# A change to a kernel

A Trainium2 kernel in raw Bass. Each change is traced through the code before it is run; then its result is given, and at the end why.

## The inputs

From the reference program:

~~~python
kernel_name = 'mk_early_fusion_d2_tok_img512_r4_0c64f0'
~~~

The reference program's inputs, by name, type and shape:

~~~text
x: float32 [64, 3, 176, 208]
txt: float32 [64, 128, 128]
L0_tok_W: float32 [128, 768]
L0_tok_b: float32 [128]
L0_tok_cls_token: float32 [1, 1, 128]
L0_tok_pos_emb: float32 [1, 144, 1]
L0_attn_Wq: float32 [128, 128]
L0_attn_bq: float32 [128]
L0_attn_Wk: float32 [128, 128]
L0_attn_bk: float32 [128]
L0_attn_Wv: float32 [128, 128]
L0_attn_bv: float32 [128]
L0_attn_Wo: float32 [128, 128]
L0_attn_bo: float32 [128]
L0_attn_gamma: float32 [128]
L0_attn_beta: float32 [128]
L0_ffn_Wr: float32 [8, 128]
L0_ffn_br: float32 [8]
L0_ffn_W1: float32 [8, 128, 256]
L0_ffn_b1: float32 [8, 256]
L0_ffn_W2: float32 [8, 256, 128]
L0_ffn_b2: float32 [8, 128]
L1_attn_Wq: float32 [128, 128]
L1_attn_Wk: float32 [128, 128]
L1_attn_Wv: float32 [128, 128]
L1_attn_Wg: float32 [128, 8]
L1_attn_Wo: float32 [128, 128]
L1_attn_bo: float32 [128]
L1_ffn_Wg: float32 [128, 16]
L1_ffn_bg: float32 [16]
L1_ffn_We: float32 [16, 128, 128]
L1_ffn_be: float32 [16, 128]
~~~

## The kernel

This version passes the check below. Parts that the changes do not touch are left out, as marked.

~~~python
import concourse.bass as bass
from concourse import mybir
from contextlib import ExitStack
B = 64
D = 128
PATCHES = 143
LX = PATCHES + 1
TXT = 128
L = LX + TXT
KC = 768 // 128
H = 8
DH = D // H
T = L // H
HALF = L // 2
E1 = 8
HID = 256
E2 = 16
PHI = 2 * DH
FK = H * PHI
FW = 3 * FK + D
RT = -(-L // 3)
TILES = ((0, 0), (1, RT), (2, L - RT))
KT = ((0, RT), (RT, RT), (2 * RT, L - 2 * RT))
SUB = 32
# ... lines 25 to 31 stand in the diff
    def __init__(self, eng, s, per_round):
        self.eng, self.s, self.per_round, self.n, self.r = eng, s, per_round, 0, 0
    def start(self, r):
        self.n, self.r = 0, r
    def link(self, ins):
        self.n += 1
        ins.then_inc(self.s, 1)
        self.eng.wait_ge(self.s, self.r * self.per_round + self.n)
    def end(self):
        assert self.n == self.per_round, (self.n, self.per_round)
def known(b, least):
    return not isinstance(b, int) or b >= least
def images(nc, x, txt, tok_w, pos, vecs, wqkv, wo, wr, br, w1, w2, b2, wp, ident, tri, expert_rows, h2_d, feat_d):
# ... lines 45 to 47 left out
    AX = mybir.AxisListType
    ctx = ExitStack()
    with ctx:
# ... lines 51 to 61 left out
        w2_s = sb("w2_s", [128, E1, 2, D])
        b2_s = sb("b2_s", [E1, D])
        wp_s = sb("wp_s", [128, 3 * D + H])
        ident_s = sb("ident_s", [128, 128])
# ... lines 66 to 72 left out
        def vec(name):
            i = VECS.index(name)
            return vec_s[:, i:i + 1]
# ... lines 76 to 84 left out
        qkd = sb("qkd", [DH + 1, 3, H, L])
        vaug = sb("vaug", [RT, H, 3, DH + 1])
        nmx = sb("nmx", [RT, 2, 3])
# ... lines 88 to 104 left out
        gl = sb("gl", [128, 2, 2, L])
        hs = sb("hs", [128, 2, 2, L])
        h2 = sb("h2", [128, L])
        x3 = sb("x3", [128, L])
        relu = sb("relu", [RT, 3, 2, H, PHI])
        prod = sb("prod", [RT, 3, 2 * H, PHI])
        fsum = sb("fsum", [RT, 3, 2 * H])
        val = sb("val", [RT, 3, H, DH])
        bta = sb("bta", [RT, 3, H])
        feat = sb("feat", [RT, 3, FW])
        P = ctx.enter_context(nc.psum_tensor("P1", [128, 8, 512], f32))
# ... lines 116 to 136 left out
        v_tr = sem("v_tr")
        vaug_ready = sem("vaug_ready")
        s_mm = sem("s_mm")
        max_ready = sem("max_ready")
        max_tr = sem("max_tr")
        max_row = sem("max_row")
# ... lines 143 to 160 left out
        up_mm = sem("up_mm")
        gelu_done = sem("gelu_done")
        bc_mm = sem("bc_mm")
        hs_ready = sem("hs_ready")
        down_mm = sem("down_mm")
        h2_ready = sem("h2_ready")
        h2_stored = sem("h2_stored")
        proj_mm = sem("proj_mm")
        proj_out = sem("proj_out")
        feat_ready = sem("feat_ready")
        feat_stored = sem("feat_stored")
        router_step = sem("router_step")
        feature_step = sem("feature_step")
        class Norm:
            def __init__(self, name, half):
# ... lines 176 to 183 left out
                self.bc_mm = sem(name + "_bc_mm")
                self.ready = sem(name + "_ready")
        ln1, lny, ln2, ln3 = Norm("ln1", 0), Norm("lny", 1), Norm("ln2", 1), Norm("ln3", 0)
        loads = [(tokw_s, tok_w), (vec_s, vecs), (wqkv_s, wqkv), (wo_s, wo), (wr_s, wr), (br_s, br), (w1_s, w1),
                 (w2_s, w2), (b2_s, b2), (wp_s, wp), (ident_s, ident), (tri_s, tri), (erow_s, expert_rows),
                 (pos_s, pos)]
# ... lines 190 to 204 stand in the diff
                return b if isinstance(b, int) else sp.snap(b)
            def load_x(b):
                sp.dma_start(xb[:, :, :], x[bass.ds(b, 1)].rearrange("o p c n -> p (o c) n")).then_inc(x_in, 16)
            def load_txt(b, p):
                sp.dma_start(h0[:, p, LX:L], txt[bass.ds(b, 1)].rearrange("o p n -> p (o n)")).then_inc(txt_in, 16)
            def relayout(a, s):
                for j in range(H):
                    sp.dma_start(qkd[1:DH + 1, a, :, j * T:(j + 1) * T],
# ... lines 213 to 220 stand in the diff
                    if start and known(i, 1):
                        if tail:
                            sp.wait_ge(h1_ready, i)
                        load_txt(ahead, 1 - p)
                    if heads:
                        if tail and not start:
                            sp.wait_ge(h1_ready, i)
                        sp.wait_ge(ctx_out, (i + 1) * H)
                        sp.dma_start(ctx_d.rearrange("j d n -> d j n"), ctxu[:, :, :]).then_inc(ctx_stored, 16)
# ... lines 230 to 235 stand in the diff
                        sp.wait_ge(v_out, i + 2)
                        sp.dma_start(qkv_d.rearrange("j d n -> (j d) n"),
                                     qkvT[:, :, :].rearrange("p a n -> p (a n)")).then_inc(qkv_stored, 16)
                        sp.wait_ge(qkv_stored, (i + 2) * 16)
# ... lines 240 to 251 stand in the diff
                          .then_inc(h2_stored, 16)
            for dst, src in loads:
                sp.dma_start(dst[:], src).then_inc(consts_in, 16)
# ... lines 255 to 268 left out
            sp.wait_ge(h2_stored, B * 16)
            sp.wait_ge(feat_stored, B * 48)
        @block.tensor
        def _(pe):
            mm = nc.tensor.matmul
            def mean(n, src):
                mm(P[:, 6, 0:L], mean_w[:, :], src, start=True, stop=True).then_inc(n.mean_mm, 1)
# ... lines 276 to 280 left out
            def spread(n, b):
                pe.wait_ge(n.diag_ready, b + 1)
                for t, s in TILES:
                    last = mm(P[:, 7, s:s + RT], ones_s[0:RT, :], diag[:, n.half, t, :], start=True, stop=True)
                last.then_inc(n.bc_mm, 1)
            def begin(k, b, p):
                if k == 0:
                    pe.wait_ge(x_in, (b + 1) * 16)
                    for c in range(KC):
                        last = mm(P[:, 6, 0:PATCHES], tokw_s[:, c, :], xb[:, c, :], start=(c == 0), stop=(c == KC - 1))
                    last.then_inc(tok_mm, 1)
                elif k == 1:
                    pe.wait_ge(h0_ready, b + 1)
                    pe.wait_ge(txt_in, (b + 1) * 16)
# ... lines 295 to 353 stand in the diff
                    last.then_inc(comb_tr, 1)
            def scores(b, h):
                for a in range(2):
                    for t, (k0, nk) in enumerate(KT):
                        last = mm(P[0:nk, a, t * HALF:(t + 1) * HALF], qkd[:, 0, h, k0:k0 + nk],
                                  qkd[:, 1, h, a * HALF:(a + 1) * HALF], start=True, stop=True)
                last.then_inc(s_mm, 1)
            def shifted(b, h):
                pe.wait_ge(max_row, b * H + h + 1)
                if h:
                    pe.wait_ge(probs, b * H + h)
                for a in range(2):
                    for t, (k0, nk) in enumerate(KT):
                        last = mm(P[0:nk, 2 + a, t * HALF:(t + 1) * HALF], qkd[:, 1, h, k0:k0 + nk],
                                  qkd[:, 0, h, a * HALF:(a + 1) * HALF], start=True, stop=True)
                last.then_inc(st_mm, 1)
            def values(b, h):
                pe.wait_ge(probs, b * H + h + 1)
                if h:
                    pe.wait_ge(ctx_out, b * H + h)
                for t, (k0, nk) in enumerate(KT):
                    last = mm(P[0:DH + 1, 4, 0:L], vaug[0:nk, h, t, :], pT[0:nk, h % 2, t, :],
                              start=(t == 0), stop=(t == 2))
                last.then_inc(pv_mm, 1)
            def up(b, e):
                if e >= 2:
                    pe.wait_ge(gelu_done, b * 2 * E1 + 2 * (e - 1))
                for k in range(2):
# ... lines 382 to 390 stand in the diff
                        pe.wait_ge(k_in, (i + 1) * 16 * H)
                        pe.wait_ge(v_in, (i + 1) * 16 * H)
                        if known(i, 2):
                            pe.wait_ge(h2_ready, i - 1)
                        scores(i, 0)
                        for h in range(H):
                            for t, (k0, nk) in enumerate(KT):
                                c = (h * 3 + t) * (DH + 1)
# ... lines 399 to 423 stand in the diff
                        values(i, H - 1)
                    if experts:
                        up(i - 1, 0)
                        pe.wait_ge(combT_ready, i)
                        if heads:
                            pe.wait_ge(ctx_out, (i + 1) * H)
                        mm(P[:, 5, 0:L], b2_s[:, :], combT[:, :], start=True, stop=False)
                    for e in range(E1):
# ... lines 432 to 455 stand in the diff
        @block.gpsimd
        def _(pool):
            pool.memset(zero_row[:, :], 0.0).then_inc(zeros_set, 1)
            pool.memset(qkd[0:1, 0, :, :], 0.0).then_inc(row_cleared, 1)
            pool.wait_ge(zeros_set, 1)
            zeros = zero_row[:, :].unsqueeze(1).to_broadcast([1, H, L])
            with pool.Fori(0, B - 1) as b:
                pool.wait_ge(st_mm, (b + 1) * H)
                nc.gpsimd.tensor_tensor(qkd[0:1, 0, :, :], zeros, zeros, ALU.add).then_inc(row_cleared, 1)
        @block.scalar
        def _(act):
            A = nc.scalar.activation
            def squares(n, b):
                act.wait_ge(n.centred, b + 1)
                A(sq[:, n.half, :], xc[:, n.half, :], ACT.Square).then_inc(n.squared, 1)
            def deviation(n, b):
                act.wait_ge(n.var_mm, b + 1)
                A(sd[:, n.half, :], P[0:RT, 7, 0:3], ACT.Sqrt, bias=eps_s[0:RT, :]).then_inc(n.sd_ready, 1)
            def begin(k, b):
                if k == 1:
# ... lines 476 to 487 stand in the diff
                act.wait_ge(proj_mm, b * 3 + t + 1)
                src = P[0:RT, 6 + t % 2, :]
                kq = src[:, 0:2 * D].rearrange("p (a h d) -> p a h d", a=2, h=H)
# ... lines 491 to 525 stand in the diff
                act.wait_ge(pv_mm, b * H + h + 1)
                if h == 0 and known(b, 1):
# ... lines 528 to 544 stand in the diff
                              P[0:RT, 2:4, 0:3 * HALF].rearrange("p a (t c) -> p a t c", t=3),
                              ACT.Exp, scale=DH ** -0.5).then_inc(probs, 1)
                        if tail:
# ... lines 548 to 561 stand in the diff
                            if project:
# ... lines 563 to 569 stand in the diff
        def _(dve):
            V = nc.vector
            mid = Chain(dve, router_step, ROUTER_STEPS)
            mem = Chain(dve, feature_step, FEATURE_STEPS)
            def centre(n, src, b):
                dve.wait_ge(n.mean_mm, b + 1)
                V.tensor_tensor(xc[:, n.half, :], src, P[:, 6, 0:L], ALU.subtract).then_inc(n.centred, 1)
            def invert(n, b):
                dve.wait_ge(n.sd_ready, b + 1)
                V.reciprocal(rstd[:, n.half, :], sd[:, n.half, :]).then_inc(n.rstd_ready, 1)
                dve.wait_ge(n.rstd_ready, b + 1)
                V.tensor_tensor(diag[:, n.half, :, :], ident_s[0:RT, 0:RT].unsqueeze(1).to_broadcast([RT, 3, RT]),
                                rstd[:, n.half, :].unsqueeze(2).to_broadcast([RT, 3, RT]), ALU.mult)\
                 .then_inc(n.diag_ready, 1)
            def scaled(n, dst, b):
                dve.wait_ge(n.bc_mm, b + 1)
                V.tensor_tensor(dst, xc[:, n.half, :], P[:, 7, 0:L], ALU.mult).then_inc(n.ready, 1)
            def begin(k, b, p):
                if k == 0:
                    dve.wait_ge(tok_mm, b + 1)
                    V.tensor_tensor(h0[:, p, 1:LX], P[:, 6, 0:PATCHES], pos_s[:, 1:LX], ALU.add).then_inc(h0_ready, 1)
                elif k == 1:
# ... lines 592 to 636 stand in the diff
            def middle(k, b, p):
                if k == 0:
                    mid.start(b)
                    dve.wait_ge(den_in, (b + 1) * 16)
                    mid.link(V.reciprocal(den[:, :], den[:, :]))
                    dve.wait_ge(cfm_in, (b + 1) * 16)
                    V.tensor_tensor(cfm[:, :], cfm[:, :], den[:, :], ALU.mult).then_inc(cfm_ready, 1)
                elif k == 1:
                    dve.wait_ge(wo_mm, b + 1)
                    V.scalar_tensor_tensor(y1[:, :], P[:, 6, 0:L], vec("bo"), xn1[:, p, :], ALU.add, ALU.add)\
                     .then_inc(y1_ready, 1)
# ... lines 648 to 675 stand in the diff
                    mid.link(V.tensor_tensor(ex[:, :, :], ex[:, :, :], r8[:, :].unsqueeze(2).to_broadcast([RT, 3, E1]),
                                             ALU.mult))
                    mine = ex[:, :, :].unsqueeze(3).to_broadcast([RT, 3, E1, E1])
                    other = ex[:, :, :].unsqueeze(2).to_broadcast([RT, 3, E1, E1])
                    mid.link(V.tensor_tensor(cmp1[:, :, :, :], other, mine, ALU.is_gt))
                    mid.link(V.tensor_tensor(cmp2[:, :, :, :], other, mine, ALU.is_equal))
                    mid.link(V.tensor_tensor(cmp2[:, :, :, :], cmp2[:, :, :, :],
                                             tri_s[0:RT, :, :].unsqueeze(1).to_broadcast([RT, 3, E1, E1]), ALU.mult))
                    mid.link(V.tensor_tensor(cmp1[:, :, :, :], cmp1[:, :, :, :], cmp2[:, :, :, :], ALU.add))
                    mid.link(V.tensor_reduce(rank[:, :, :], cmp1[:, :, :, :], AX.X, ALU.add))
# ... lines 686 to 723 stand in the diff
                            dve.wait_ge(h2_stored, (i - 1) * 16)
                        V.tensor_tensor(h2[:, :], h1[:, :], P[:, 5, 0:L], ALU.add).then_inc(h2_ready, 1)
            V.memset(mean_w[:, :], 1.0 / D).then_inc(consts_set, 1)
            V.memset(ones_s[:, :], 1.0).then_inc(consts_set, 1)
            V.memset(eps_s[:, :], 1e-5).then_inc(consts_set, 1)
            V.memset(qkd[0:1, 1:3, :, :], 1.0).then_inc(consts_set, 1)
            V.memset(P[:, :, :], 0.0).then_inc(consts_set, 1)
            dve.wait_ge(consts_in, 16 * len(loads))
            dve.wait_ge(consts_set, 5)
            V.tensor_scalar(pos_s[:, 1:LX], pos_s[:, 1:LX], vec("tok_b"), None, ALU.add).then_inc(pos_ready, 1)
            V.tensor_scalar(h0[:, :, 0:1], pos_s[:, 0:1].unsqueeze(1).to_broadcast([128, 2, 1]), vec("cls"), None,
# ... lines 735 to 741 stand in the diff
    f32 = mybir.dt.float32
    ALU = mybir.AluOpType
    ACT = mybir.ActivationFunctionType
    NSUB = -(-L // SUB)
    LAST = (L - SUB) // 2
    ctx = ExitStack()
    with ctx:
# ... lines 749 to 753 left out
        eye_s = sb("eye_s", [128, SUB, 4, SUB])
        mask_s = sb("mask_s", [128, B])
# ... lines 756 to 767 left out
        P = ctx.enter_context(nc.psum_tensor("P2", [128, 8, 512], f32))
# ... lines 769 to 800 left out
        def _(sp):
            def at(b):
                return b if isinstance(b, int) else sp.snap(b)
            def sub(n, p0):
                quads = [at(p0 + 4 * c) for c in range(QUADS)]
                for c in range(QUADS):
                    if c >= 2 or known(n, 1):
                        sp.wait_ge(kqt_ready, n * PAIRS + 4 * (c - 1))
                    for k in range(2):
                        sp.dma_start(kin[B * k:B * k + B, c % 2, :, :],
                                     feat_v[k][:, bass.ds(quads[c], 4), 0:3 * FK]).then_inc(k_loaded[c % 2], 16)
                if known(n, 1):
                    sp.wait_ge(r2_ready, n * QUADS)
                for k in range(2):
                    sp.dma_start(vin[B * k:B * k + B, :, :],
                                 feat_v[k][:, bass.ds(quads[0], PAIRS), 3 * FK:FW]).then_inc(v_loaded, 16)
# ... lines 817 to 829 left out
        def _(pe):
            mm = nc.tensor.matmul
# ... lines 832 to 950 left out
        def _(act):
            A = nc.scalar.activation
            def sub(n):
# ... lines 954 to 968 left out
                for i in range(0, 2 * NT, 2):
                    act.wait_ge(low_tr, n * 2 * NT + i + 1)
                    A(low[:, 4 * (i // 2):4 * (i // 2) + 4, 0:3:2, :],
                      P[:, 4 + i % 4, :].rearrange("p (t k s) -> p t k s", t=4, k=2)[:, :, :, 0:SUB],
                      ACT.Copy, scale=-1.0).then_inc(low_even, 1)
                for i in range(0, NT, 2):
                    act.wait_ge(inv_tr, n * NT + i + 1)
                    A(invT[:, :, 4 * i:4 * i + 4].rearrange("p q t -> p t q"),
                      P[:, 4 + i % 4, :].rearrange("p (t q) -> p t q", t=4), ACT.Copy).then_inc(invT_even, 1)
                def take_u1(c):
                    act.wait_ge(u1_mm, n * QUADS + c + 1)
                    A(u1[:, c % 2, :, :].rearrange("p a n -> p (a n)"), P[:, c % 2, :], ACT.Copy).then_inc(u1_ready, 1)
                def take_u2(c):
                    act.wait_ge(u2_mm, n * QUADS + c + 1)
                    A(u2[:, c % 2, :, :].rearrange("p a n -> p (a n)"), P[:, c % 2, :], ACT.Copy).then_inc(u2_ready, 1)
# ... lines 984 to 993 left out
        def _(dve):
            V = nc.vector
            chain = Chain(dve, solve_step, SOLVE_STEPS)
            def sub(n):
# ... lines 998 to 1006 left out
                for i in range(1, 2 * NT, 2):
                    dve.wait_ge(low_tr, n * 2 * NT + i + 1)
                    V.tensor_scalar(low[:, 4 * (i // 2):4 * (i // 2) + 4, 1:4:2, :],
                                    P[:, 4 + i % 4, :].rearrange("p (t k s) -> p t k s", t=4, k=2)[:, :, :, SUB:B],
                                    -1.0, None, ALU.mult).then_inc(low_odd, 1)
# ... lines 1012 to 1014 left out
                for s in range(SUB - 1):
# ... lines 1016 to 1019 left out
                    ins = V.tensor_tensor(inv[:, below, :, 0:s + 1], inv[:, below, :, 0:s + 1],
# ... lines 1021 to 1050 left out
def experts_out(nc, read_d, h2_d, vecs, wo1, wg, bg, we, be, ident, expert_numbers, out):
# ... lines 1052 to 1055 left out
    AX = mybir.AxisListType
    R = B // GRP
    ctx = ExitStack()
    with ctx:
# ... lines 1060 to 1096 left out
        P = ctx.enter_context(nc.psum_tensor("P3", [128, 8, 512], f32))
# ... lines 1098 to 1131 left out
        def _(sp):
            def at(b):
                return b if isinstance(b, int) else sp.snap(b)
# ... lines 1135 to 1139 left out
            def load_h2(first):
                sp.dma_start(h2[:, :, :], h2_d[bass.ds(first, GRP)].rearrange("o p n -> p o n")).then_inc(h2_in, 16)
# ... lines 1142 to 1145 left out
            for dst, src in loads:
                sp.dma_start(dst[:], src).then_inc(consts3_in, 16)
# ... lines 1148 to 1160 left out
        def _(pe):
            mm = nc.tensor.matmul
            def group(r):
# ... lines 1164 to 1170 left out
                for u in range(GRP):
                    pe.wait_ge(rf_ready, r * GRP + u + 1)
                    mm(P[:, 2 * u, 0:L], wo1_s[:, :], rf[:, u, :], start=True, stop=True).then_inc(wo1_mm, 1)
                for u in range(GRP):
                    pe.wait_ge(h3_ready, r * GRP + u + 1)
                    mm(P[:, 2 * u, 0:L], mean3[:, :], h3[:, u, :], start=True, stop=True).then_inc(mean_mm, 1)
# ... lines 1177 to 1191 left out
                mm(P[:, 3, 0:GRP], ones3[0:1, :], gate[:, :], start=True, stop=True).then_inc(gate_mm, 1)
                for u in range(GRP):
                    pe.wait_ge(wsel_ready, r * GRP + u + 1)
                    mm(P[:, 2 * u, 0:L], wsel[:, u, :], x4[:, u, :], start=True, stop=True).then_inc(y_mm, 1)
# ... lines 1196 to 1201 left out
        def _(act):
            A = nc.scalar.activation
            def group(r):
                for u in range(GRP):
                    act.wait_ge(read_tr, r * GRP + u + 1)
                    A(rf[:, u, :], P[:, 2 * u, 0:L], ACT.Copy).then_inc(rf_ready, 1)
                for u in range(GRP):
                    act.wait_ge(centred, r * GRP + u + 1)
                    A(sq[:, u, :], xc[:, u, :], ACT.Square).then_inc(squared, 1)
                for u in range(GRP):
                    act.wait_ge(var_mm, r * GRP + u + 1)
                    A(sd[:, u, :], P[0:RT, 2 * u + 1, 0:3], ACT.Sqrt, bias=eps3[0:RT, :]).then_inc(sd_ready, 1)
                act.wait_ge(sc_ready, r + 1)
                A(sc[:, :, :], sc[:, :, :], ACT.Exp).then_inc(sc_exp, 1)
                act.wait_ge(gate_mm, r + 1)
                A(gcol[:, :], P[:, 3, 0:GRP], ACT.Copy).then_inc(gcol_ready, 1)
                for u in range(GRP):
                    e = act.value_load(best[0:1, u:u + 1], min_val=0, max_val=E2 - 1)
                    act.wait_ge(gcol_ready, r + 1)
                    A(wsel[:, u, :], we_s[:, bass.ds(e * D, D)], ACT.Copy, scale=gcol[:, u:u + 1]).then_inc(wsel_ready, 1)
                    A(bsel[:, u:u + 1], be_s[:, bass.ds(e, 1)], ACT.Copy, scale=gcol[:, u:u + 1]).then_inc(bsel_ready, 1)
# ... lines 1223 to 1228 left out
        def _(dve):
            V = nc.vector
            chain = Chain(dve, gate_step, GATE_STEPS)
            def group(r):
# ... lines 1233 to 1242 left out
                for u in range(GRP):
                    dve.wait_ge(sd_ready, r * GRP + u + 1)
                    V.reciprocal(rstd[:, u, :], sd[:, u, :]).then_inc(rstd_ready, 1)
# ... lines 1246 to 1249 left out
                for u in range(GRP):
                    dve.wait_ge(spread_mm, r * GRP + u + 1)
                    V.tensor_tensor(x4[:, u, :], xc[:, u, :], P[:, 2 * u + 1, 0:L], ALU.mult).then_inc(x4_ready, 1)
                dve.wait_ge(x4_ready, (r + 1) * GRP)
                V.tensor_reduce(msum[:, :], x4[:, :, :], AX.X, ALU.add).then_inc(msum_ready, GRP)
# ... lines 1255 to 1281 left out
            V.memset(mean3[:, :], 1.0 / D).then_inc(consts3_set, 1)
# ... lines 1283 to 1288 left out
def early_fusion(nc, x, txt, tok_w, pos, vecs, wqkv, wo, wr, br, w1, w2, b2, wp, wo1, wg, bg, we, be,
# ... lines 1290 to 1292 left out
    feat_d = nc.dram_tensor("feat_d", [B, L, FW], f32).ap()
# ... lines 1294 to 1344 left out
~~~

## The check

Each version is built for the chip and then run in the instruction-level simulator with its race detector on. The run must end, and the outputs must be finite and agree with the reference within bounds. A version can fail by a data race, a semaphore race, a deadlock, NaN or inf, wrong values, a read of memory that it has not written, or a refusal by the build. The simulator fills memory that was never written with NaN and refuses most reads of bytes that still belong to an earlier tile.

## Change 1, to the kernel above

~~~diff
--- before.py
+++ after.py
@@ -25,7 +25,7 @@
 PAIRS = 16
 QUADS = PAIRS // 4
 GRP = 4
-ROUTER_STEPS, FEATURE_STEPS, SOLVE_STEPS, GATE_STEPS = 11, 10, 2 * (SUB - 1), 10
+ROUTER_STEPS, FEATURE_STEPS, SOLVE_STEPS, GATE_STEPS = 11, 11, 2 * (SUB - 1), 10
 VECS = ("tok_b", "cls", "bq", "bk", "bv", "bo", "gamma", "beta", "bo1") + tuple(f"b1_{i}" for i in range(2 * E1))
 NV = len(VECS)
 class Chain:
@@ -190,15 +190,18 @@
         NSET = 6
         block = ctx.enter_context(nc.Block())
         def schedule(round_):
-            round_(0, 0, tail=False, experts=False, project=False)
-            round_(1, 1, project=False)
-            round_(2, 0)
-            with round_.eng.Fori(3, B - 2, 2) as i:
+            round_(0, 0, with_features=False, tail=False, experts=False, project=False)
+            round_(1, 1, with_features=False, project=False)
+            round_(2, 0, with_features=False)
+            round_(3, 1)
+            round_(4, 0)
+            with round_.eng.Fori(5, B - 2, 2) as i:
                 round_(i, 1)
                 round_(i + 1, 0)
             round_(B - 1, 1, start=False)
             round_(B, 0, heads=False, start=False)
             round_(B + 1, 1, heads=False, start=False, tail=False, experts=False)
+            round_(B + 2, 0, heads=False, start=False, tail=False, experts=False, project=False)
         @block.sync
         def _(sp):
             def at(b):
@@ -213,8 +216,9 @@
                                  qkv_d[j, :, a * L:(a + 1) * L].rearrange("d (h t) -> d h t", h=H)).then_inc(s, 16)
             class Round:
                 eng = sp
-                def __call__(self, i, p, heads=True, tail=True, experts=True, start=True, project=True):
-                    ahead, behind, last = at(i + 1), at(i - 1), at(i - 2)
+                def __call__(self, i, p, with_features=True, heads=True, tail=True, experts=True, start=True,
+                             project=True):
+                    ahead, behind, last = at(i + 1), at(i - 1), at(i - 3)
                     if start:
                         sp.wait_ge(tok_mm, i + 1)
                         load_x(ahead)
@@ -230,6 +234,12 @@
                         sp.wait_ge(ctx_stored, (i + 1) * 16)
                         sp.dma_start(cfm[:, :], ctx_d[:, 1:DH + 1, :]).then_inc(cfm_in, 16)
                         sp.dma_start(den[:, :], ctx_d[:, 0:1, :].to_broadcast([H, DH, L])).then_inc(den_in, 16)
+                    if with_features:
+                        sp.wait_ge(feat_ready, i - 2)
+                        for t, s in TILES:
+                            r = 2 * RT - s if t == 2 else 0
+                            sp.dma_start(feat_d[bass.ds(last, 1), s + r:s + RT, :].rearrange("o p n -> (o p) n"),
+                                         feat[r:RT, t, :]).then_inc(feat_stored, 16)
                     if start:
                         sp.wait_ge(q_out, i + 2)
                         sp.wait_ge(k_out, i + 2)
@@ -240,12 +250,6 @@
                         relayout(0, q_in)
                         relayout(1, k_in)
                         relayout(2, v_in)
-                    if project:
-                        sp.wait_ge(feat_ready, i - 1)
-                        for t, s in TILES:
-                            r = 2 * RT - s if t == 2 else 0
-                            sp.dma_start(feat_d[bass.ds(last, 1), s + r:s + RT, :].rearrange("o p n -> (o p) n"),
-                                         feat[r:RT, t, :]).then_inc(feat_stored, 16)
                     if experts:
                         sp.wait_ge(h2_ready, i)
                         sp.dma_start(h2_d[bass.ds(behind, 1)].rearrange("o p n -> p (o n)"), h2[:, :])\
@@ -295,59 +299,63 @@
                     mean(ln1, h0[:, p, :])
                 elif k == 2:
                     variance(ln1, b)
-                elif k == 3:
+                elif k == 4:
                     spread(ln1, b)
-                elif k == 4:
+                elif k == 5:
                     pe.wait_ge(ln1.ready, b + 1)
                     mm(P[:, 6, 0:L], wqkv_s[:, 0, :], xn1[:, p, :], start=True, stop=True).then_inc(q_mm, 1)
                     mm(P[:, 7, 0:L], wqkv_s[:, 1, :], xn1[:, p, :], start=True, stop=True).then_inc(k_mm, 1)
-                elif k == 5:
+                elif k == 6:
                     pe.wait_ge(q_out, b + 1)
                     mm(P[:, 6, 0:L], wqkv_s[:, 2, :], xn1[:, p, :], start=True, stop=True).then_inc(v_mm, 1)
             def finish(k, b, after_begin):
-                if k == 6:
+                if k == 7:
                     pe.wait_ge(h2_ready, b + 1)
                     if after_begin:
                         pe.wait_ge(v_out, b + 4)
+                    else:
+                        pe.wait_ge(proj_out, b * 3)
                     mean(ln3, h2[:, :])
-                elif k == 7:
+                elif k == 8:
                     if after_begin:
                         pe.wait_ge(k_out, b + 4)
                     variance(ln3, b)
-                elif k == 8:
+                elif k == 10:
                     spread(ln3, b)
-                elif k == 9:
+                elif k == 11:
                     pe.wait_ge(ln3.ready, b + 1)
                     for t in range(2):
                         mm(P[0:RT, 6 + t, 0:3 * D + H], x3[:, t * RT:(t + 1) * RT], wp_s[:, :],
                            start=True, stop=True).then_inc(proj_mm, 1)
-                elif k == 10:
+                elif k == 12:
                     pe.wait_ge(proj_out, b * 3 + 1)
                     mm(P[0:RT, 6, 0:3 * D + H], x3[:, L - RT:L], wp_s[:, :], start=True, stop=True).then_inc(proj_mm, 1)
             def middle(k, b):
                 if k == 1:
                     pe.wait_ge(cfm_ready, b + 1)
+                    if known(b, 2):
+                        pe.wait_ge(proj_out, (b - 1) * 3)
                     mm(P[:, 6, 0:L], wo_s[:, :], cfm[:, :], start=True, stop=True).then_inc(wo_mm, 1)
                 elif k == 2:
                     pe.wait_ge(y1_ready, b + 1)
                     mean(lny, y1[:, :])
                 elif k == 3:
                     variance(lny, b)
-                elif k == 4:
+                elif k == 5:
                     spread(lny, b)
-                elif k == 6:
+                elif k == 8:
                     pe.wait_ge(h1_ready, b + 1)
                     mean(ln2, h1[:, :])
-                elif k == 7:
+                elif k == 9:
                     variance(ln2, b)
-                elif k == 8:
+                elif k == 11:
                     spread(ln2, b)
-                elif k == 9:
+                elif k == 12:
                     pe.wait_ge(ln2.ready, b + 1)
                     for t, s in TILES:
                         last = mm(P[0:RT, 7, t * E1:(t + 1) * E1], x2[:, s:s + RT], wr_s[:, :], start=True, stop=True)
                     last.then_inc(router_mm, 1)
-                elif k == 12:
+                elif k == 15:
                     pe.wait_ge(comb_ready, b + 1)
                     for t, s in TILES:
                         last = nc.tensor.transpose(P[0:E1, 6, s:s + RT], comb[:, t, :], ident_s[0:RT, 0:RT])
@@ -382,9 +390,23 @@
                     last = mm(P[:, 2 * (e % 2) + k, 0:L], w1_s[:, e, k * D:(k + 1) * D], x2[:, :],
                               start=True, stop=True)
                 last.then_inc(up_mm, 1)
+            def down(b, e):
+                pe.wait_ge(hs_ready, b * E1 + e + 1)
+                for k in range(2):
+                    last = mm(P[:, 5, 0:L], w2_s[:, e, k, :], hs[:, e % 2, k, :],
+                              start=False, stop=(e == E1 - 1 and k == 1))
+                last.then_inc(down_mm, 1)
+            def maxima(b, h):
+                pe.wait_ge(max_ready, b * H + h + 1)
+                if h:
+                    pe.wait_ge(max_row, b * H + h)
+                for t, (k0, nk) in enumerate(KT):
+                    last = nc.tensor.transpose(P[0:1, 5, k0:k0 + nk], nmx[0:nk, h % 2, t:t + 1], ident_s[0:nk, 0:nk])
+                last.then_inc(max_tr, 1)
             class Round:
                 eng = pe
-                def __call__(self, i, p, heads=True, tail=True, experts=True, start=True, project=True):
+                def __call__(self, i, p, with_features=True, heads=True, tail=True, experts=True, start=True,
+                             project=True):
                     if heads:
                         pe.wait_ge(row_cleared, i + 1)
                         pe.wait_ge(q_in, (i + 1) * 16 * H)
@@ -399,25 +421,19 @@
                                 last = nc.tensor.transpose(P[0:nk, 5, c:c + DH + 1], qkd[:, 2, h, k0:k0 + nk],
                                                            ident_s[0:DH + 1, 0:DH + 1])
                         last.then_inc(v_tr, 1)
+                        pe.wait_ge(vaug_ready, i + 1)
+                        maxima(i, 0)
                     for h in range(H):
-                        if heads:
-                            pe.wait_ge(max_ready, i * H + h + 1)
-                            if h == 0:
-                                pe.wait_ge(vaug_ready, i + 1)
-                            else:
-                                pe.wait_ge(max_row, i * H + h)
-                            for t, (k0, nk) in enumerate(KT):
-                                last = nc.tensor.transpose(P[0:1, 5, k0:k0 + nk], nmx[0:nk, h % 2, t:t + 1],
-                                                           ident_s[0:nk, 0:nk])
-                            last.then_inc(max_tr, 1)
-                            if h:
-                                values(i, h - 1)
+                        if heads and h + 1 < H:
+                            scores(i, h + 1)
+                        if heads and h:
+                            values(i, h - 1)
                         if tail:
                             middle(2 * h, i - 1)
+                        if heads and h + 1 < H:
+                            maxima(i, h + 1)
                         if heads:
                             shifted(i, h)
-                            if h + 1 < H:
-                                scores(i, h + 1)
                         if tail:
                             middle(2 * h + 1, i - 1)
                     if heads:
@@ -432,24 +448,19 @@
                         if experts:
                             if e + 1 < E1:
                                 up(i - 1, e + 1)
+                            if e:
+                                down(i - 1, e - 1)
                             mm(P[:, 4, 0:L], erow_s[:, e, :], combT[:, :], start=True, stop=True).then_inc(bc_mm, 1)
-                        if start:
-                            begin(2 * e, i + 1, 1 - p)
-                        if project:
-                            finish(2 * e, i - 2, start)
-                        if experts:
-                            pe.wait_ge(hs_ready, (i - 1) * E1 + e + 1)
-                            for k in range(2):
-                                last = mm(P[:, 5, 0:L], w2_s[:, e, k, :], hs[:, e % 2, k, :],
-                                          start=False, stop=(e == E1 - 1 and k == 1))
-                            last.then_inc(down_mm, 1)
-                        if start:
-                            begin(2 * e + 1, i + 1, 1 - p)
-                        if project:
-                            finish(2 * e + 1, i - 2, start)
+                        for k in (2 * e, 2 * e + 1):
+                            if start:
+                                begin(k, i + 1, 1 - p)
+                            if project:
+                                finish(k, i - 2, start)
+                    if experts:
+                        down(i - 1, E1 - 1)
             pe.wait_ge(consts_in, 16 * len(loads))
             pe.wait_ge(consts_set, NSET)
-            for k in range(6):
+            for k in range(7):
                 begin(k, 0, 0)
             pe.wait_ge(v_out, 1)
             schedule(Round())
@@ -476,12 +487,12 @@
                     squares(ln1, b)
                 elif k == 2:
                     deviation(ln1, b)
-                elif k == 4:
+                elif k == 5:
                     act.wait_ge(q_mm, b + 1)
                     A(qkvT[:, 0, :], P[:, 6, 0:L], ACT.Identity, bias=vec("bq")).then_inc(q_out, 1)
                     act.wait_ge(k_mm, b + 1)
                     A(qkvT[:, 1, :], P[:, 7, 0:L], ACT.Identity, bias=vec("bk")).then_inc(k_out, 1)
-                elif k == 5:
+                elif k == 6:
                     act.wait_ge(v_mm, b + 1)
                     A(qkvT[:, 2, :], P[:, 6, 0:L], ACT.Identity, bias=vec("bv")).then_inc(v_out, 1)
             def take(b, t):
@@ -491,35 +502,35 @@
                 A(relu[:, t, :, :, 0:DH], kq, ACT.Relu)
                 A(relu[:, t, :, :, DH:PHI], kq, ACT.Relu, scale=-1.0)
                 A(val[:, t, :, :], src[:, 2 * D:3 * D].rearrange("p (h d) -> p h d", h=H), ACT.Copy)
-                A(bta[:, t, :], src[:, 3 * D:3 * D + H], ACT.Exp, scale=-1.0).then_inc(proj_out, 1)
+                A(bta[:, t, :], src[:, 3 * D:3 * D + H], ACT.Tanh, scale=0.5).then_inc(proj_out, 1)
             def finish(k, b):
-                if k == 6:
+                if k == 7:
                     squares(ln3, b)
-                elif k == 7:
+                elif k == 8:
                     deviation(ln3, b)
-                elif k == 9:
+                elif k == 11:
                     if known(b, 1):
                         act.wait_ge(feat_ready, b)
                     take(b, 0)
                     take(b, 1)
-                elif k == 10:
+                elif k == 12:
                     take(b, 2)
             def middle(k, b):
                 if k == 2:
                     squares(lny, b)
                 elif k == 3:
                     deviation(lny, b)
-                elif k == 4:
+                elif k == 5:
                     act.wait_ge(lny.ready, b + 1)
                     A(z2[:, :], z1[:, :], ACT.Identity, bias=vec("beta"), scale=vec("gamma")).then_inc(z2_ready, 1)
-                elif k == 6:
+                elif k == 8:
                     squares(ln2, b)
-                elif k == 7:
+                elif k == 9:
                     deviation(ln2, b)
-                elif k == 10:
+                elif k == 13:
                     act.wait_ge(lg_ready, b + 1)
                     A(ex[:, :, :], lg[:, :, :], ACT.Exp).then_inc(ex_ready, 1)
-                elif k == 12:
+                elif k == 15:
                     act.wait_ge(comb_tr, b + 1)
                     A(combT[:, :], P[0:E1, 6, 0:L], ACT.Copy).then_inc(combT_ready, 1)
             def context(b, h):
@@ -528,17 +539,29 @@
                     act.wait_ge(ctx_stored, b * 16)
                 A(ctxu[:, :, h * T:(h + 1) * T], P[0:DH + 1, 4, 0:L].rearrange("p (j t) -> p j t", j=H),
                   ACT.Copy).then_inc(ctx_out, 1)
+            def row(b, h):
+                act.wait_ge(max_tr, b * H + h + 1)
+                A(qkd[0:1, 0, h, :], P[0:1, 5, 0:L], ACT.Copy).then_inc(max_row, 1)
+            def gelu(b, e):
+                act.wait_ge(up_mm, b * E1 + e + 1)
+                if e >= 2:
+                    act.wait_ge(hs_ready, b * E1 + e - 1)
+                for k in range(2):
+                    A(gl[:, e % 2, k, :], P[:, 2 * (e % 2) + k, 0:L], ACT.Gelu,
+                      bias=vec(f"b1_{2 * e + k}")).then_inc(gelu_done, 1)
             class Round:
                 eng = act
-                def __call__(self, i, p, heads=True, tail=True, experts=True, start=True, project=True):
+                def __call__(self, i, p, with_features=True, heads=True, tail=True, experts=True, start=True,
+                             project=True):
+                    if heads:
+                        row(i, 0)
                     for h in range(H):
-                        if heads:
-                            act.wait_ge(max_tr, i * H + h + 1)
-                            A(qkd[0:1, 0, h, :], P[0:1, 5, 0:L], ACT.Copy).then_inc(max_row, 1)
-                            if h:
-                                context(i, h - 1)
+                        if heads and h:
+                            context(i, h - 1)
                         if tail:
                             middle(2 * h, i - 1)
+                        if heads and h + 1 < H:
+                            row(i, h + 1)
                         if heads:
                             act.wait_ge(st_mm, i * H + h + 1)
                             A(pT[:, h % 2, :, :].rearrange("p t (a c) -> p a t c", a=2),
@@ -548,14 +571,11 @@
                             middle(2 * h + 1, i - 1)
                     if heads:
                         context(i, H - 1)
+                    if experts:
+                        gelu(i - 1, 0)
                     for e in range(E1):
-                        if experts:
-                            act.wait_ge(up_mm, (i - 1) * E1 + e + 1)
-                            if e >= 2:
-                                act.wait_ge(hs_ready, (i - 1) * E1 + e - 1)
-                            for k in range(2):
-                                A(gl[:, e % 2, k, :], P[:, 2 * (e % 2) + k, 0:L], ACT.Gelu,
-                                  bias=vec(f"b1_{2 * e + k}")).then_inc(gelu_done, 1)
+                        if experts and e + 1 < E1:
+                            gelu(i - 1, e + 1)
                         for k in (2 * e, 2 * e + 1):
                             if start:
                                 begin(k, i + 1)
@@ -563,7 +583,7 @@
                                 finish(k, i - 2)
             act.wait_ge(consts_in, 16 * len(loads))
             act.wait_ge(consts_set, NSET)
-            for k in range(6):
+            for k in range(7):
                 begin(k, 0)
             schedule(Round())
         @block.vector
@@ -592,45 +612,50 @@
                     dve.wait_ge(h0_ready, b + 1)
                     dve.wait_ge(txt_in, (b + 1) * 16)
                     centre(ln1, h0[:, p, :], b)
-                elif k == 2:
+                elif k == 3:
                     invert(ln1, b)
-                elif k == 3:
+                elif k == 4:
                     scaled(ln1, xn1[:, p, :], b)
             def finish(k, b):
-                if k == 6:
+                if k == 7:
                     dve.wait_ge(h2_ready, b + 1)
                     centre(ln3, h2[:, :], b)
-                elif k == 7:
+                elif k == 9:
                     invert(ln3, b)
-                elif k == 8:
+                elif k == 10:
                     scaled(ln3, x3[:, :], b)
-                elif k == 11:
+            def features(k, b):
+                r = relu[:, :, :, :, :].rearrange("p t a h f -> p t (a h) f")
+                g = bta[:, :, :].unsqueeze(3)
+                if k == 1:
                     mem.start(b)
                     dve.wait_ge(proj_out, (b + 1) * 3)
-                    r = relu[:, :, :, :, :].rearrange("p t a h f -> p t (a h) f")
-                    mem.link(V.tensor_tensor(prod[:, :, :, 1:PHI], r[:, :, :, 1:PHI], r[:, :, :, 0:PHI - 1], ALU.mult))
                     mem.link(V.tensor_tensor(prod[:, :, :, 0:1], r[:, :, :, 0:1], r[:, :, :, PHI - 1:PHI], ALU.mult))
-                elif k == 12:
-                    mem.link(V.tensor_reduce(fsum[:, :, :], prod[:, :, :, :], AX.X, ALU.add))
+                elif k in (2, 4):
+                    q = slice((k // 2 - 1) * H, k // 2 * H)
+                    mem.link(V.tensor_tensor(prod[:, :, q, 1:PHI], r[:, :, q, 1:PHI], r[:, :, q, 0:PHI - 1], ALU.mult))
+                elif k in (6, 7):
+                    q = slice((k - 6) * H, (k - 5) * H)
+                    mem.link(V.tensor_reduce(fsum[:, :, q], prod[:, :, q, :], AX.X, ALU.add))
+                elif k == 8:
                     mem.link(V.tensor_scalar(fsum[:, :, :], fsum[:, :, :], 1e-6, None, ALU.add))
                     mem.link(V.reciprocal(fsum[:, :, :], fsum[:, :, :]))
-                    mem.link(V.tensor_scalar(bta[:, :, :], bta[:, :, :], 1.0, None, ALU.add))
-                    mem.link(V.reciprocal(bta[:, :, :], bta[:, :, :]))
+                    mem.link(V.tensor_scalar(bta[:, :, :], bta[:, :, :], 0.5, 0.5, ALU.mult, ALU.add))
                     if known(b, 1):
                         dve.wait_ge(feat_stored, b * 48)
-                elif k in (13, 14):
-                    a = k - 13
+                elif k in (9, 10):
+                    a = k - 9
                     c = 2 * FK * a
                     f = V.tensor_tensor(feat[:, :, c:c + FK].rearrange("p t (h f) -> p t h f", h=H),
                                         prod[:, :, a * H:(a + 1) * H, :],
                                         fsum[:, :, a * H:(a + 1) * H].unsqueeze(3).to_broadcast([RT, 3, H, PHI]),
                                         ALU.mult)
                     mem.link(f)
-                elif k == 15:
-                    g = bta[:, :, :].unsqueeze(3)
+                elif k == 12:
                     mem.link(V.tensor_tensor(feat[:, :, FK:2 * FK].rearrange("p t (h f) -> p t h f", h=H),
                                              feat[:, :, 0:FK].rearrange("p t (h f) -> p t h f", h=H),
                                              g.to_broadcast([RT, 3, H, PHI]), ALU.mult))
+                elif k == 13:
                     V.tensor_tensor(feat[:, :, 3 * FK:FW].rearrange("p t (h f) -> p t h f", h=H),
                                     val[:, :, :, :], g.to_broadcast([RT, 3, H, DH]), ALU.mult).then_inc(feat_ready, 1)
                     mem.end()
@@ -648,28 +673,28 @@
                 elif k == 2:
                     dve.wait_ge(y1_ready, b + 1)
                     centre(lny, y1[:, :], b)
-                elif k == 3:
+                elif k == 4:
                     invert(lny, b)
-                elif k == 4:
+                elif k == 5:
                     scaled(lny, z1[:, :], b)
-                elif k == 5:
+                elif k == 6:
                     dve.wait_ge(z2_ready, b + 1)
                     V.tensor_tensor(h1[:, :], h0[:, p, :], z2[:, :], ALU.add).then_inc(h1_ready, 1)
-                elif k == 6:
+                elif k == 8:
                     dve.wait_ge(h1_ready, b + 1)
                     centre(ln2, h1[:, :], b)
-                elif k == 7:
+                elif k == 10:
                     invert(ln2, b)
-                elif k == 8:
+                elif k == 11:
                     scaled(ln2, x2[:, :], b)
-                elif k == 9:
+                elif k == 12:
                     dve.wait_ge(router_mm, b + 1)
                     mid.link(V.tensor_tensor(lg[:, :, :], P[0:RT, 7, 0:3 * E1].rearrange("p (t e) -> p t e", t=3),
                                              br_s[0:RT, :].unsqueeze(1).to_broadcast([RT, 3, E1]), ALU.add))
                     mid.link(V.tensor_reduce(r8[:, :], lg[:, :, :], AX.X, ALU.max))
                     V.tensor_tensor(lg[:, :, :], lg[:, :, :], r8[:, :].unsqueeze(2).to_broadcast([RT, 3, E1]),
                                     ALU.subtract).then_inc(lg_ready, 1)
-                elif k == 11:
+                elif k == 14:
                     dve.wait_ge(ex_ready, b + 1)
                     mid.link(V.tensor_reduce(r8[:, :], ex[:, :, :], AX.X, ALU.add))
                     mid.link(V.reciprocal(r8[:, :], r8[:, :]))
@@ -686,38 +711,43 @@
                     V.scalar_tensor_tensor(comb[:, :, :], rank[:, :, :], 2.0, ex[:, :, :], ALU.is_lt, ALU.mult)\
                      .then_inc(comb_ready, 1)
                     mid.end()
+            def maximum(b, h):
+                dve.wait_ge(s_mm, b * H + h + 1)
+                if h >= 2:
+                    dve.wait_ge(max_tr, b * H + h - 1)
+                V.tensor_reduce(nmx[:, h % 2, :], P[0:RT, 0:2, 0:3 * HALF].rearrange("p a (t c) -> p t a c", t=3),
+                                AX.XY, ALU.max, negate=True).then_inc(max_ready, 1)
             class Round:
                 eng = dve
-                def __call__(self, i, p, heads=True, tail=True, experts=True, start=True, project=True):
+                def __call__(self, i, p, with_features=True, heads=True, tail=True, experts=True, start=True,
+                             project=True):
+                    if heads:
+                        maximum(i, 0)
+                        dve.wait_ge(v_tr, i + 1)
+                        V.tensor_copy(vaug[:, :, :, :], P[0:RT, 5, 0:H * 3 * (DH + 1)].rearrange(
+                            "p (h t d) -> p h t d", h=H, t=3)).then_inc(vaug_ready, 1)
                     for h in range(H):
-                        if heads:
-                            dve.wait_ge(s_mm, i * H + h + 1)
-                            if h >= 2:
-                                dve.wait_ge(max_tr, i * H + h - 1)
-                            V.tensor_reduce(nmx[:, h % 2, :],
-                                            P[0:RT, 0:2, 0:3 * HALF].rearrange("p a (t c) -> p t a c", t=3),
-                                            AX.XY, ALU.max, negate=True).then_inc(max_ready, 1)
-                            if h == 0:
-                                dve.wait_ge(v_tr, i + 1)
-                                V.tensor_copy(vaug[:, :, :, :], P[0:RT, 5, 0:H * 3 * (DH + 1)].rearrange(
-                                    "p (h t d) -> p h t d", h=H, t=3)).then_inc(vaug_ready, 1)
-                        if tail:
-                            middle(2 * h, i - 1, 1 - p)
-                            middle(2 * h + 1, i - 1, 1 - p)
+                        if heads and h + 1 < H:
+                            maximum(i, h + 1)
+                        for k in (2 * h, 2 * h + 1):
+                            if tail:
+                                middle(k, i - 1, 1 - p)
+                            if with_features:
+                                features(k, i - 3)
                     for e in range(E1):
+                        if experts:
+                            dve.wait_ge(gelu_done, (i - 1) * 2 * E1 + 2 * e + 2)
+                            dve.wait_ge(bc_mm, (i - 1) * E1 + e + 1)
+                            if e >= 2:
+                                dve.wait_ge(down_mm, (i - 1) * E1 + e - 1)
+                            V.tensor_tensor(hs[:, e % 2, :, :], gl[:, e % 2, :, :],
+                                            P[:, 4, 0:L].unsqueeze(1).to_broadcast([128, 2, L]), ALU.mult)\
+                             .then_inc(hs_ready, 1)
                         for k in (2 * e, 2 * e + 1):
                             if start:
                                 begin(k, i + 1, 1 - p)
                             if project:
                                 finish(k, i - 2)
-                            if experts and k % 2 == 0:
-                                dve.wait_ge(gelu_done, (i - 1) * 2 * E1 + 2 * e + 2)
-                                dve.wait_ge(bc_mm, (i - 1) * E1 + e + 1)
-                                if e >= 2:
-                                    dve.wait_ge(down_mm, (i - 1) * E1 + e - 1)
-                                V.tensor_tensor(hs[:, e % 2, :, :], gl[:, e % 2, :, :],
-                                                P[:, 4, 0:L].unsqueeze(1).to_broadcast([128, 2, L]), ALU.mult)\
-                                 .then_inc(hs_ready, 1)
                     if experts:
                         dve.wait_ge(down_mm, i * E1)
                         if known(i, 2):
@@ -735,7 +765,7 @@
                             ALU.add).then_inc(consts_set, 1)
             dve.wait_ge(pos_ready, 1)
             dve.wait_ge(consts_set, NSET)
-            for k in range(6):
+            for k in range(7):
                 begin(k, 0, 0)
             schedule(Round())
 def memory(nc, feat_d, ident, eye_blocks, read_mask, read_d):
~~~

### Trace

1. Hunks in order.
 - FEATURE_STEPS goes from 10 to 11.
 - `schedule` gains `with_features`, peels rounds 3 and 4, starts the loop at 5, and adds round B+2.
 - SP: `last` becomes i-3. The feat store moves before the q/k/v relayout and waits for `feat_ready` i-2.
 - PE: begin, finish and middle are renumbered, with new `proj_out` waits. `down` and `maxima` become helpers, and scores/maxima run one head ahead (banks 0, 1, 5).
 - ACT: `row` and `gelu` become helpers issued one ahead. `bta` comes from Tanh.
 - DVE: `features` moves into the head loop for b = i-3, `maximum` runs one ahead, and hs comes first in each expert slot.
 - The prologues run range(7).

2. Does the schedule cover each image once? B = 64. Rounds 0 to 4 are explicit, and Fori(5, 62, 2) gives 5, 7, ..., 61, so it covers 5 to 62. Rounds 63, 64, 65 and 66 follow. Parities are 3→1, 5→1, 63→1, 64→0, 66→0, all consistent. Features run in rounds 3 to 66, b = 0 to 63. Finish runs in rounds 2 to 65, b = 0 to 63. The SP stores reach 64*48, equal to the final wait.

3. Does the chain count agree? Links: k=1 one, k=2 and 4 two, k=6 and 7 two, k=8 three, k=9 and 10 two, k=12 one. The sum is 11, so `assert self.n == self.per_round` holds. k=13 calls `mem.end()`, and its own op carries only `feat_ready`.

4. Are the values the same? The old beta was 1/(1+exp(-x)). The new one is 0.5*tanh(0.5x)+0.5, the same sigmoid. `prod` element 0 uses r0*r31; slices 0:8 and 8:16 give elements 1 to 31 from r[j]*r[j-1]. All are linked before the reductions at k=6 and 7, each over its own half. fsum gets 1e-6 and then the reciprocal, after both. `feat` 0:FK is linked at k=9 before k=12 reads it. `bta` is linked at k=8 before k=12 and 13. Every feature operand is in SBUF and written before use.

5. Can take(b) overwrite relu, val or bta while features(b-1) still reads them? In round i, take is for b = i-2 and waits `feat_ready, b`, which is i-2. The features op for i-3 raises the count to exactly i-2, in the head loop of the same round. Round 2 has b=0 and no wait; round 3 waits for 1, met by features(0). The last reader carries `feat_ready`, and the earlier readers were waited on through `link`. In the other direction, features waits `proj_out, (b+1)*3`, signalled by takes one round back.

6. Can `feat` be overwritten before its store? k=8 waits `feat_stored, b*48` before k=9. Stores of b-1 were issued in round i-1, and the next store is not issued before `feat_ready` b+1, so the 48 per image cannot be filled by later DMAs. This respects the Trainium skill's DMA page, where only a full count means that the data landed.

7. Attention banks at slot h. scores(h+1) writes banks 0 and 1. PE has already waited `max_ready` h+1 inside maxima(h), so maximum(h) has finished reading. maxima(h+1) writes bank 5 after `max_row` h+1, so row(h) has read it. maxima(i,0) follows `vaug_ready`, closing the V transposes in bank 5. For `nmx`, maximum(h+1) waits `max_tr` h, so maxima(h-1) has used that slot. shifted(h) waits `probs` h for banks 2 and 3. values(h-1) waits `ctx_out` h-1 for bank 4.

8. Does row(h+1) spoil the zero row that scores(h+1) needs? It waits `max_tr` h+2, and on PE maxima(h+1) follows scores(h+1). The Trainium skill's tensor engine page says that matmuls complete in program order, so the read is over. pT[h%2] is rewritten after `st_mm` h+1, issued behind values(h-1), so values(h-2) has finished.

9. Can the head loop deadlock? Slot h on PE: scores(h+1), values(h-1), middle(2h), maxima(h+1), shifted(h), middle(2h+1). DVE maximum(h+1) needs scores(h+1) and maxima(h-1), both issued earlier. ACT row(h+1) needs maxima(h+1), behind middle(2h) on PE.
 - middle(2) on PE needs y1 from DVE k=1, in slot 0.
 - variance at 3 needs ACT squares at 2, which needs DVE centre at 2.
 - spread at 5 needs DVE invert at 4, which needs ACT deviation at 3.
 - mean at 8 needs h1 from DVE 6, which needs z2 from ACT 5.
 - Router: PE 12, DVE 12, ACT 13, DVE 14, PE 15, ACT 15.
 Every edge goes to an equal or earlier slot, in an order without a return edge.

10. Expert loop, slot e: PE runs up(e+1), down(e-1), bc(e). up(e+1) waits for gelu(e-1). down(e-1) waits `hs_ready`, which also frees bank 4 for bc(e). ACT gelu(e+1) waits `hs_ready` e for its gl slot, given by hs(e-1), whose bc was issued before. DVE hs(e) waits `down_mm` for down(e-2), issued in slot e-1. For e<2 the previous round's end wait `down_mm, i*E1` protects hs. down(i-1, 7) ends PE's round, so no next-round score or value meets an unfinished gelu or hs read. DVE's h2 add waits for it; the next round waits `h2_ready, i-1` before bank 5.

11. Banks 6 and 7 are the delicate ones, since take(b,2) reads bank 6 at the round's end. In round i middle has b = i-1 and waits `proj_out, (b-1)*3` = (i-2)*3, precisely the takes of i-3 from round i-1. For i=3 that is 3, from image 0. For i=1 and 2 no projection came before, and the q/k/v reads are closed by the v_in chain behind `v_out`. In round B the wait is 62*3, the takes of image 61.

12. Finish at k=7 with start waits `v_out, b+4` = i+2, the value begin(i+1) raises at k=6, so ln1 and ln3 never overlap on half 0. Without start it waits `proj_out, b*3`; in round 65 that is 63*3, from round 64. The comb transpose in bank 6 is closed by `combT_ready`. Projection into 6 and 7 follows ln3.ready. The third projection waits for take 0.

13. Can SP hang? In round i it waits in order for tok_mm, h1_ready, ctx_out, feat_ready i-2. Features(i-3) needs only takes and stores from the round before, so that is met. x and txt for i+1 are already issued before the expert slots need them, cfm and den before the next round. Then q_out, k_out, v_out and h2_ready follow. Round 66 has features alone: DVE needs 64*3 takes and `feat_stored` 63*48, both met.

14. Prologue: range(7) reaches begin k=6, the V projection, on PE and ACT; PE then waits `v_out, 1`. DVE k=5 and 6 match no branch. `variance` and the SP prologue are left out; no printed line conflicts with them.

15. Weighing: no fault was found in counts, banks, buffers or values. The riskiest new access is the wo matmul into bank 6 now that takes end at the round's end, closed by `pe.wait_ge(proj_out, (b - 1) * 3)`. Next is the take over relu/val/bta, closed by `act.wait_ge(feat_ready, b)`. The version is forecast to pass.

Verdict before the run: it passes the check (chance of passing: 89 in 100).

### Result

The version passed the check.

## Why change 1 passed

A near version failed with a data race:

~~~text
PsumBankConflict: PSUM bank conflict (core 0): PE WRITE(P1) and the earlier Activation READ(P1) both use PSUM bank 6, partitions 0-31, and nothing orders them: the earlier instruction is Activation instruction #4210 and engine PE is only synchronized with Activation instructions through #4206.
Prior Instruction I-4463 : ACT Activation out=[dt.float32@bta_set+16:[[24, 91], [1, 8]]] in=[dt.float32@P1_set+3456:[[4096, 91], [1, 8]], 0, 0.5, 0] func=ActivationFunctionType.Tanh  update:S[proj_out]++1
[cut]
~~~

From that version to this one:

~~~diff
--- before.py
+++ after.py
@@ -314,4 +314,6 @@
                     if after_begin:
                         pe.wait_ge(v_out, b + 4)
+                    else:
+                        pe.wait_ge(proj_out, b * 3)
                     mean(ln3, h2[:, :])
                 elif k == 8:
~~~

The easiest break is at the end of the pipeline. In round 65 there is no head or tail work and `start=False`, so the first PE write to bank 6 is `mean(ln3, h2[:, :])` for b = 63. Bank 6 was last read by ACT in `take(62, 2)`.

In the passing kernel DVE ran the features of image 62 inside round 64. It waited for `proj_out` before the add that raises `h2_ready`, so `pe.wait_ge(h2_ready, b + 1)` also covered the take. The change moves features into the next round's head loop and also issues `take(b, 2)` behind the last `gelu`, and with both `h2_ready` no longer implies that.

The added `pe.wait_ge(proj_out, b * 3)` restores the order: 63*3 = 189 covers all takes through image 62. With `start=True`, `pe.wait_ge(v_out, b + 4)` serves instead, because ACT raises that `v_out` after the earlier takes. In round 64 the wo matmul's wait for 62*3 already covers image 61.

The near version lacks only the else branch. Its message pairs a PE write with an ACT Tanh read at P1+3456, which is column 384 of bank 6. The output `bta_set+16` means t = 2. The image is not printed; 62 is likely. The ordering rule comes from the message and from the PSUM page, which has two engines on one bank and quadrant collide.

On a chip. No chip run of this version is shown, and a pass in the simulator leaves that open.

The trace in hindsight. Step 12 decided it: it gave the else wait for round 65 as 63*3, from round 64, which recounts correctly. Step 11 closed the matching risk for the wo matmul. Step 15 ranked the wo matmul and the relu/val/bta take as riskiest and did not name the round 65 mean, the write that the near version most likely exposed. It also did not note that `h2_ready` used to carry this order through DVE. Step 14 rested partly on left-out lines, `variance` and the SP prologue; the pass settles those for the simulator only.

To carry over. When a consumer's work moves to a later round of a software pipeline, list the waits that it used to pass on through its engine's later signals, and check the drain rounds, where the other protecting stages are switched off.
